# Causal-mask operands rebuilt from half-size picks, and the Pool queue and tile order of the expert tail rescheduled

A Trainium2 kernel in raw Bass, reviewed for correctness before it was run.

## The reference

~~~python
import numpy as np
import jax
import jax.numpy as jnp
def _softmax(x, axis=-1):
    return jax.nn.softmax(x, axis=axis)
def _gelu(x):
    return jax.nn.gelu(x, approximate=True)
def _silu(x):
    return jax.nn.silu(x)
def _sigmoid(x):
    return jax.nn.sigmoid(x)
def _layernorm(x, axis=-1, eps=1e-05):
    m = jnp.mean(x, axis=axis, keepdims=True)
    v = jnp.var(x, axis=axis, keepdims=True)
    return (x - m) / jnp.sqrt(v + eps)
def _scatter_add(tgt, idx, src, axis=0):
    return tgt.at[idx].add(src)
def _segment_sum(src, seg, n):
    return jax.ops.segment_sum(src, seg, n)
kernel_name = 'mk_decoder_preln_d1_seqx_r8_5bb291'
def setup_inputs(seed: int=0):
    np.random.seed(seed)
    _w = jnp.asarray
    def _rec_inputs():
        import jax
        import jax.numpy as jnp
        _rk = jax.random.key(seed)
        x = -0.0002928 + 1 * jax.random.normal(jax.random.fold_in(_rk, 1), (8, 256, 128), jnp.float32)
        _lenS = 256 - jax.random.randint(jax.random.fold_in(_rk, 7), (8,), 0, max(1, 256 // 4) + 1, jnp.int32)
        _lenS2 = 256 - jax.random.randint(jax.random.fold_in(_rk, 8), (8,), 0, max(1, 256 // 4) + 1, jnp.int32)
        _ctx_1024P = jax.random.normal(jax.random.fold_in(_rk, 11), (8, 16, 128), jnp.float32)
        _ctx_1024c = jax.random.dirichlet(jax.random.fold_in(_rk, 511), 0.3 * jnp.ones((16,), jnp.float32), (8, 256))
        _ctx_1024t = jnp.einsum('bsk,bkd->bsd', _ctx_1024c, _ctx_1024P)
        _ctx_1024t = _ctx_1024t * jax.lax.rsqrt(jnp.mean(jnp.square(_ctx_1024t)) + 1e-12) * 0.953939
        ctx_1024 = -1.39393e-06 + 0.999914 * (_ctx_1024t + 0.3 * jax.random.normal(jax.random.fold_in(_rk, 611), (8, 256, 128), jnp.float32))
        return (x, ctx_1024)
    x, ctx_1024 = _rec_inputs()
    def _L0_attn_setup():
        import jax, jax.numpy as jnp
        import numpy as np
        DIM = 128
        HEADS = 16
        DIM_HEAD = 64
        DIM_INNER = HEADS * DIM_HEAD
        SCALE = DIM_HEAD ** (-0.5)
        def rmsnorm(x, w):
            eps = jnp.asarray(jnp.finfo(x.dtype).eps, x.dtype)
            var = jnp.mean(jnp.square(x), axis=-1, keepdims=True)
            return x * jax.lax.rsqrt(var + eps) * w
        key = jax.random.key(seed)
        ks = jax.random.split(key, 6)
        tokens = jax.random.normal(ks[0], (2, 256, DIM), dtype=jnp.float32)
        norm_w = jnp.ones((DIM,), dtype=jnp.float32)
        Wq = jax.random.normal(ks[1], (DIM, DIM_INNER), dtype=jnp.float32) * 0.02
        Wkv = jax.random.normal(ks[2], (DIM, 2 * DIM_INNER), dtype=jnp.float32) * 0.02
        Wout = jax.random.normal(ks[3], (DIM_INNER, DIM), dtype=jnp.float32) * 0.02
        Wg = jax.random.normal(ks[4], (DIM, HEADS), dtype=jnp.float32) * 0.02
        return {'tokens': tokens, 'norm_w': norm_w, 'Wq': Wq, 'Wkv': Wkv, 'Wout': Wout, 'Wg': Wg}
    _L0_attn_all = _L0_attn_setup()
    _L0_attn_in = {k: v for k, v in _L0_attn_all.items() if k in ('norm_w', 'Wq', 'Wkv', 'Wout', 'Wg')}
    del _L0_attn_all
    def _L0_xattn_setup():
        import jax, jax.numpy as jnp
        import numpy as np
        import math
        HIDDEN = 128
        HEADS = 16
        HEAD = HIDDEN // HEADS
        SCALE_BASE = 512.0
        def _gammas(heads):
            return 1.0 - jnp.exp(jnp.linspace(math.log(1.0 / 32.0), math.log(1.0 / 512.0), heads))
        def _xpos(x, downscale):
            S, d = (x.shape[2], x.shape[3])
            half = d // 2
            base_scale = (jnp.arange(0, d, 2, dtype=jnp.float32) + 0.4 * d) / (1.4 * d)
            pos = jnp.arange(S, dtype=jnp.float32)
            scale = base_scale[None, :] ** (pos / SCALE_BASE)[:, None]
            if downscale:
                scale = 1.0 / scale
            inv_freq = 1.0 / 10000.0 ** (jnp.arange(half, dtype=jnp.float32) / half)
            sinusoid = pos[:, None] * inv_freq[None, :]
            sin = jnp.repeat(jnp.sin(sinusoid) * scale, 2, axis=-1)
            cos = jnp.repeat(jnp.cos(sinusoid) * scale, 2, axis=-1)
            x1 = x[..., ::2]
            x2 = x[..., 1::2]
            rot = jnp.stack([-x2, x1], axis=-1).reshape(x.shape)
            return x * cos + rot * sin
        def _decay_mask(S, gammas):
            n = jnp.arange(S)[:, None]
            m = jnp.arange(S)[None, :]
            diff = (n - m).astype(jnp.float32)
            mask = n >= m
            pw = jnp.maximum(diff, 0.0)[None, :, :]
            return jnp.where(mask[None, :, :], gammas[:, None, None] ** pw, 0.0)
        def retention_forward(Q, K, V):
            B, S, _ = Q.shape
            def split(x, hd):
                return x.reshape(B, S, HEADS, hd).transpose(0, 2, 1, 3)
            q = _xpos(split(Q, HEAD), downscale=False)
            k = _xpos(split(K, HEAD), downscale=True)
            v = split(V, HEAD)
            D = _decay_mask(S, _gammas(HEADS).astype(Q.dtype))
            scores = jnp.einsum('bhsd,bhtd->bhst', q, k) * D[None]
            out = jnp.einsum('bhst,bhtd->bhsd', scores, v)
            return out.transpose(0, 2, 1, 3).reshape(B, S, HEADS * HEAD)
        key = jax.random.key(seed)
        kq, kk, kv = jax.random.split(key, 3)
        B, S = (2, 256)
        return {'Q': jax.random.normal(kq, (B, S, HIDDEN), dtype=jnp.float32), 'K': jax.random.normal(kk, (B, S, HIDDEN), dtype=jnp.float32), 'V': jax.random.normal(kv, (B, S, HIDDEN), dtype=jnp.float32)}
    _L0_xattn_all = _L0_xattn_setup()
    _L0_xattn_in = {k: v for k, v in _L0_xattn_all.items() if k in ()}
    del _L0_xattn_all
    def _L0_ffn_setup():
        import jax, jax.numpy as jnp
        import numpy as np
        D = 128
        H = 512
        E = 12
        K = 3
        B, S = (1, 256)
        key = jax.random.key(seed)
        ks = jax.random.split(key, 6)
        scale = 0.02
        x = jax.random.normal(ks[0], (B, S, D), dtype=jnp.float32)
        Wg = jax.random.normal(ks[1], (D, E), dtype=jnp.float32) * scale
        Wup = jax.random.normal(ks[2], (E, D, H), dtype=jnp.float32) * scale
        bup = jax.random.normal(ks[3], (E, H), dtype=jnp.float32) * scale
        Wdown = jax.random.normal(ks[4], (E, H, D), dtype=jnp.float32) * scale
        bdown = jax.random.normal(ks[5], (E, D), dtype=jnp.float32) * scale
        return {'x': x, 'Wg': Wg, 'Wup': Wup, 'bup': bup, 'Wdown': Wdown, 'bdown': bdown}
    _L0_ffn_all = _L0_ffn_setup()
    _L0_ffn_in = {k: v for k, v in _L0_ffn_all.items() if k in ('Wg', 'Wup', 'bup', 'Wdown', 'bdown')}
    del _L0_ffn_all
    return {'x': x, 'ctx_1024': ctx_1024, 'L0_attn_norm_w': _L0_attn_in['norm_w'], 'L0_attn_Wq': _L0_attn_in['Wq'], 'L0_attn_Wkv': _L0_attn_in['Wkv'], 'L0_attn_Wout': _L0_attn_in['Wout'], 'L0_attn_Wg': _L0_attn_in['Wg'], 'L0_ffn_Wg': _L0_ffn_in['Wg'], 'L0_ffn_Wup': _L0_ffn_in['Wup'], 'L0_ffn_bup': _L0_ffn_in['bup'], 'L0_ffn_Wdown': _L0_ffn_in['Wdown'], 'L0_ffn_bdown': _L0_ffn_in['bdown']}
def reference(x, ctx_1024, L0_attn_norm_w, L0_attn_Wq, L0_attn_Wkv, L0_attn_Wout, L0_attn_Wg, L0_ffn_Wg, L0_ffn_Wup, L0_ffn_bup, L0_ffn_Wdown, L0_ffn_bdown):
    import jax
    import jax.numpy as jnp
    def _L0_attn_ref(tokens, norm_w, Wq, Wkv, Wout, Wg):
        import jax, jax.numpy as jnp
        import numpy as np
        DIM = 128
        HEADS = 16
        DIM_HEAD = 64
        DIM_INNER = HEADS * DIM_HEAD
        SCALE = DIM_HEAD ** (-0.5)
        def rmsnorm(x, w):
            eps = jnp.asarray(jnp.finfo(x.dtype).eps, x.dtype)
            var = jnp.mean(jnp.square(x), axis=-1, keepdims=True)
            return x * jax.lax.rsqrt(var + eps) * w
        b, n, _ = tokens.shape
        x = rmsnorm(tokens, norm_w)
        q = x @ Wq
        kv = x @ Wkv
        k, v = jnp.split(kv, 2, axis=-1)
        def split_heads(t):
            return t.reshape(b, n, HEADS, DIM_HEAD).transpose(0, 2, 1, 3)
        q, k, v = map(split_heads, (q, k, v))
        sim = jnp.einsum('bhid,bhjd->bhij', q, k) * SCALE
        causal_mask = jnp.triu(jnp.ones((n, n), dtype=bool), k=1)
        sim = jnp.where(causal_mask, jnp.asarray(-jnp.finfo(sim.dtype).max, sim.dtype), sim)
        attn = jax.nn.softmax(sim, axis=-1)
        out = jnp.einsum('bhij,bhjd->bhid', attn, v)
        gates = jax.nn.sigmoid(x @ Wg)
        gates = gates.transpose(0, 2, 1)[..., None]
        out = gates * out
        out = out.transpose(0, 2, 1, 3).reshape(b, n, DIM_INNER)
        return out @ Wout
    def _L0_xattn_ref(Q, K, V):
        import jax, jax.numpy as jnp
        import numpy as np
        import math
        HIDDEN = 128
        HEADS = 16
        HEAD = HIDDEN // HEADS
        SCALE_BASE = 512.0
        def _gammas(heads):
            return 1.0 - jnp.exp(jnp.linspace(math.log(1.0 / 32.0), math.log(1.0 / 512.0), heads))
        def _xpos(x, downscale):
            S, d = (x.shape[2], x.shape[3])
            half = d // 2
            base_scale = (jnp.arange(0, d, 2, dtype=jnp.float32) + 0.4 * d) / (1.4 * d)
            pos = jnp.arange(S, dtype=jnp.float32)
            scale = base_scale[None, :] ** (pos / SCALE_BASE)[:, None]
            if downscale:
                scale = 1.0 / scale
            inv_freq = 1.0 / 10000.0 ** (jnp.arange(half, dtype=jnp.float32) / half)
            sinusoid = pos[:, None] * inv_freq[None, :]
            sin = jnp.repeat(jnp.sin(sinusoid) * scale, 2, axis=-1)
            cos = jnp.repeat(jnp.cos(sinusoid) * scale, 2, axis=-1)
            x1 = x[..., ::2]
            x2 = x[..., 1::2]
            rot = jnp.stack([-x2, x1], axis=-1).reshape(x.shape)
            return x * cos + rot * sin
        def _decay_mask(S, gammas):
            n = jnp.arange(S)[:, None]
            m = jnp.arange(S)[None, :]
            diff = (n - m).astype(jnp.float32)
            mask = n >= m
            pw = jnp.maximum(diff, 0.0)[None, :, :]
            return jnp.where(mask[None, :, :], gammas[:, None, None] ** pw, 0.0)
        def retention_forward(Q, K, V):
            B, S, _ = Q.shape
            def split(x, hd):
                return x.reshape(B, S, HEADS, hd).transpose(0, 2, 1, 3)
            q = _xpos(split(Q, HEAD), downscale=False)
            k = _xpos(split(K, HEAD), downscale=True)
            v = split(V, HEAD)
            D = _decay_mask(S, _gammas(HEADS).astype(Q.dtype))
            scores = jnp.einsum('bhsd,bhtd->bhst', q, k) * D[None]
            out = jnp.einsum('bhst,bhtd->bhsd', scores, v)
            return out.transpose(0, 2, 1, 3).reshape(B, S, HEADS * HEAD)
        return retention_forward(Q, K, V)
    def _L0_ffn_ref(x, Wg, Wup, bup, Wdown, bdown):
        import jax, jax.numpy as jnp
        import numpy as np
        D = 128
        H = 512
        E = 12
        K = 3
        B, S = (1, 256)
        gate_logits = jnp.einsum('bsd,de->bse', x, Wg)
        topw, sel = jax.lax.top_k(gate_logits, K)
        topw = jax.nn.softmax(topw.astype(jnp.float32), axis=-1).astype(x.dtype)
        cw = jnp.einsum('bsk,bske->bse', topw, jax.nn.one_hot(sel, E, dtype=x.dtype))
        h = jax.nn.gelu(jnp.einsum('bsd,edh->ebsh', x, Wup) + bup[:, None, None, :], approximate=False)
        y = jnp.einsum('ebsh,ehd->ebsd', h, Wdown) + bdown[:, None, None, :]
        return jnp.einsum('bse,ebsd->bsd', cw, y)
    x = x + _L0_attn_ref(_layernorm(x, axis=-1), L0_attn_norm_w, L0_attn_Wq, L0_attn_Wkv, L0_attn_Wout, L0_attn_Wg)
    x = x + _L0_xattn_ref(_layernorm(x, axis=-1), ctx_1024, ctx_1024)
    x = x + _L0_ffn_ref(_layernorm(x, axis=-1), L0_ffn_Wg, L0_ffn_Wup, L0_ffn_bup, L0_ffn_Wdown, L0_ffn_bdown)
    return x
_drawn_inputs = setup_inputs
def setup_inputs(seed=0):
    import zlib
    import numpy as np
    out = dict(_drawn_inputs(seed))
    spreads = {'L0_attn_norm_w': (1.0, 0.6)}
    factors = {'L0_attn_Wq': 8.0,
     'L0_attn_Wkv': 8.0,
     'L0_attn_Wout': 8.0,
     'L0_attn_Wg': 8.0,
     'L0_ffn_Wg': 8.0,
     'L0_ffn_Wup': 8.0,
     'L0_ffn_bup': 64.0,
     'L0_ffn_Wdown': 8.0,
     'L0_ffn_bdown': 200.0}
    for name, (base, spread) in spreads.items():
        noise = np.random.default_rng([zlib.crc32(name.encode()), seed]).standard_normal(out[name].shape)
        drawn = base * np.exp(spread * noise) if base else spread * noise
        out[name] = jnp.asarray(drawn.astype(out[name].dtype))
    for name, factor in factors.items():
        out[name] = (out[name] * factor).astype(out[name].dtype)
    return out
~~~

## The kernel before

This version passed the check below.

Parts that the change does not touch are left out, as marked.

~~~python
from contextlib import ExitStack
import numpy as np
import concourse.bass as bass
from concourse import mybir
F32 = mybir.dt.float32
F32R = mybir.dt.float32r
BF16 = mybir.dt.bfloat16
I32 = mybir.dt.int32
ALU = mybir.AluOpType
ACT = mybir.ActivationFunctionType
AX = mybir.AxisListType
P = 128
B, S, D = 8, 256, 128
T = S // P
NT = B * T
H, DH = 16, 64
PAIRS = H // 2
BLOCKS = 3
RH, RD = 16, 8
HALF = RH * RD * RD // 2
E, HID, TOPK = 12, 512, 3
HC = HID // P
N = B * S
SLOTS = 256
HALVES = SLOTS // P
UNITS = (N * TOPK + E * (P - 1)) // P
EARLY = -(-((B - 2) * S * TOPK - E * (SLOTS - 1)) // SLOTS)
SMALL = E - 1
NEXT = -(-((B - 1) * S * TOPK - E * (SLOTS - 1)) // SLOTS)
LATE = -(-(UNITS - HALVES * NEXT - SMALL) // HALVES)
BIG = NEXT + LATE
PLAIN = NEXT
TILES = BIG + SMALL
DEPTH = 6
CAP = N + SLOTS
PAD = 2 * S + SLOTS
ROWS = E * CAP + SLOTS
ROW = D + 2
SKIP = 1 << 20
FOUT = 4
SCALE = DH ** -0.5
NEG = -3.0e38
FOUND = 3.0e38
LN_EPS = 1e-5
RMS_EPS = float(np.finfo(np.float32).eps)
ROOTS = "natural_log_exp_and_others"
GELUS = "gelu_and_others"
INPUT_SHIFT, RESIDUAL_SHIFT = 20, 40
MAX8 = 8
LGW = E + MAX8
def retention_tables():
# ... lines 52 to 59 left out
    sign = np.tile([-1.0, 1.0], half)
# ... lines 61 to 69 left out
def decoder(nc, x, ctx, norm_w, wq, wkv, wout, wg, f_wg, f_wup, f_bup, f_wdown, f_bdown, tables, out):
    with ExitStack() as stack:
        def sb(name, shape, dt=F32):
            return stack.enter_context(nc.sbuf_tensor(name, shape, dt))
        def bank(name):
            return stack.enter_context(nc.psum_tensor(name, [P, 512], F32))
        def sem(name):
            return stack.enter_context(nc.semaphore(name))
        x_all = sb("x_all", [P, NT, D])
        wq_sb = sb("wq_sb", [P, H * DH])
        wkv_sb = sb("wkv_sb", [P, 2 * H * DH])
        wout_sb = sb("wout_sb", [P, PAIRS, D])
        wg_sb = sb("wg_sb", [P, H])
# ... lines 83 to 85 left out
        bup_sb = sb("bup_sb", [P, E, HC])
        bup_rows = sb("bup_rows", [E * HC, P])
        xT_hi = sb("xT_hi", [P, S], F32R)
        xT_lo = sb("xT_lo", [P, S], F32R)
        xN = sb("xN", [P, S])
        xN_hi = sb("xN_hi", [P, S], F32R)
        xN_lo = sb("xN_lo", [P, S], F32R)
        qk = sb("qk", [P, 2, S])
        ident = sb("ident", [P, P])
        ident16 = sb("ident16", [P, P], BF16)
        mask16 = sb("mask16", [P, 2, P], BF16)
        ident16x = sb("ident16x", [P, P], BF16)
        mask16x = sb("mask16x", [P, 2, P], BF16)
        tri = sb("tri", [P, P])
        ones = sb("ones", [P, P])
        tri_r = sb("tri_r", [P, P], F32R)
        ones_r = sb("ones_r", [P, P], F32R)
        st6 = sb("st6", [P, NT, 6])
        mv = sb("mv", [P, NT, 2])
        rs1 = sb("rs1", [P, NT])
        ms = sb("ms", [P, NT])
        nwt = sb("nwt", [P, NT])
# ... lines 108 to 203 left out
        with ExitStack() as first:
            def early(name, shape):
                return first.enter_context(nc.sbuf_tensor(name, shape, F32R))
# ... lines 207 to 224 left out
        sc = stack.enter_context(nc.psum_tensor("sc", [P, 3, 512], F32))
# ... lines 226 to 249 left out
        FIRST, OTHERS = slice(0, P), slice(P, H * DH)
        LAST_CHAIN = 3
        def score_bank(w, h):
            return 1 if h else 2 * w
        def score_place(w, h):
# ... lines 255 to 259 left out
        dispatched, padded, ld_y = sem("dispatched"), sem("padded"), [sem(f"ld_y{c}") for c in range(NT // FOUT)]
        consts = sem("consts")
        consts_v = sem("consts_v")
        tables_ready = sem("tables_ready")
        pe_bup, a_bup, a_wqk = sem("pe_bup"), sem("a_bup"), sem("a_wqk")
        stat1 = sem("stat1")
        pe_S, pe_T, pe_PV, pe_Z, pe_XT, pe_G, pe_V, pe_OUT, pe_RET, pe_XN, pe_LG = (
            sem(n) for n in ("pe_S", "pe_T", "pe_PV", "pe_Z", "pe_XT", "pe_G", "pe_V", "pe_OUT",
                             "pe_RET", "pe_XN", "pe_LG"))
        v_nm, v_split, v_xlo, v_rg, v_norm, v_V, v_x1, v_x2, v_xn2, v_ret, v_xc3, v_xn3, v_lg, v_dl, v_xrn, v_chain = (
            sem(n) for n in ("v_nm", "v_split", "v_xlo", "v_rg", "v_norm", "v_V", "v_x1", "v_x2", "v_xn2", "v_ret", "v_xc3", "v_xn3",
                             "v_lg", "v_dl", "v_xrn", "v_chain"))
        a_P, a_PA, a_qk, a_hi_wv, a_PT, a_V, a_xT, a_xN, a_ge, a_xn3T, a_el = (
            sem(n) for n in ("a_P", "a_PA", "a_qk", "a_hi_wv", "a_PT", "a_V", "a_xT", "a_xN", "a_ge", "a_xn3T", "a_el"))
        a_kv, v_kv = sem("a_kv"), sem("v_kv")
        v_mean2, a_log1, a_guess1 = sem("v_mean2"), sem("a_log1"), sem("a_guess1")
        v_var, a_log, a_guess = sem("v_var"), sem("a_log"), sem("a_guess")
        p_kv, p_q, p_sum, p_ret, p_pack, p_keep, p_cell, p_chain = (
            sem(n) for n in ("p_kv", "p_q", "p_sum", "p_ret", "p_pack", "p_keep", "p_cell", "p_chain"))
        pe_CNT, v_hit, v_filled, v_slot, v_pad, v_first, v_next, v_plan, v_fin = (sem(n) for n in ("pe_CNT", "v_hit", "v_filled", "v_slot", "v_pad", "v_first", "v_next", "v_plan", "v_fin"))
        f_row = sem("f_row")
        f_T, f_hi, f_w, f_xg, f_up, f_gelu, f_dn, f_y, f_out = (
            sem(n) for n in ("f_T", "f_hi", "f_w", "f_xg", "f_up", "f_gelu", "f_dn", "f_y", "f_out"))
        xs = nc.dram_tensor("tokens_by_expert", (ROWS, ROW), F32, kind="Internal").ap()
        ys = nc.dram_tensor("results_by_token", (TOPK * N, D), F32, kind="Internal").ap()
        def at(b, per, k):
            if isinstance(b, tuple):
                return b[0] * per + (b[1] * per + k)
# ... lines 288 to 291 left out
        def back(b):
            return (b[0], b[1] - 1) if isinstance(b, tuple) else b - 1
        def after(b):
            return (b[0], b[1] + 1) if isinstance(b, tuple) else b + 1
# ... lines 296 to 304 left out
        def _(sp):
            x_v = x.rearrange("b (t p) d -> p (b t) d", p=P)
            sp.dma_start(x_all[:, 0:T, :], x_v[:, 0:T, :]).then_inc(ld_x, 16)
            sp.dma_start(wkv_sb[:, 0:H * DH], wkv[:, 0:H * DH]).then_inc(ld_wk, 16)
            sp.dma_start(wkv_sb[:, H * DH:], wkv[:, H * DH:]).then_inc(ld_wv, 16)
            sp.dma_start(x_all[:, T:NT, :], x_v[:, T:NT, :]).then_inc(ld_xs, 16)
            sp.dma_start(tab[:, :, :, :], tables).then_inc(ld_tab, 16)
# ... lines 312 to 320 left out
            with sp.Fori(0, B - 1) as i:
                sp.wait_ge(p_kv, at((i, 1), T, 0))
                sp.dma_start(ctx_b[:, :, :], ctx_v[bass.ds(i + 1, 1)].rearrange("a p t d -> p (a t) d")).then_inc(ld_ctx, 16)
            def load(n):
# ... lines 325 to 360 left out
            for c in range(NT // FOUT):
                for k in range(TOPK):
                    n = slice(c * FOUT, (c + 1) * FOUT)
                    sp.dma_start(y3[c][:, k, :, :], y_v[:, k, n, :]).then_inc(ld_y[c], 16)
            out_v = out.rearrange("b (t p) d -> p (b t) d", p=P)
            for c in range(NT // FOUT):
                n = slice(c * FOUT, (c + 1) * FOUT)
                sp.wait_ge(f_out, c + 1)
                sp.dma_start(out_v[:, n, :], x_all[:, n, :]).then_inc(stored, 16)
            sp.wait_ge(stored, 16 * (NT // FOUT))
            for u in range(DEPTH):
                sp.wait_ge(scattered[u], results_before(TILES + (u - TILES) % DEPTH))
        @block.gpsimd
        def _(pool):
            pool.memset(ident[:, :], 0.0).then_inc(p_chain, 1)
            pool.wait_ge(p_chain, 1)
            pool.affine_select(out=ident[:, :], in_=ident[:, :], compare_op=ALU.not_equal, fill=1.0, base=0,
                               pattern=[[-1, P]], channel_multiplier=1).then_inc(consts, 1)
            pool.memset(ident16[:, :], 0.0).then_inc(p_chain, 1)
            pool.memset(mask16[:, :, :], 0.0).then_inc(p_chain, 1)
            pool.memset(tri[:, :], 1.0).then_inc(p_chain, 1)
            pool.memset(tri16[:, :], 1.0).then_inc(p_chain, 1)
            pool.memset(upto[:, :, :], 1.0).then_inc(p_chain, 1)
            pool.wait_ge(p_chain, 6)
            pool.affine_select(out=ident16[:, :], in_=ident16[:, :], compare_op=ALU.not_equal, fill=1.0, base=0,
                               pattern=[[-1, P]], channel_multiplier=1).then_inc(consts, 1)
            pool.affine_select(out=mask16[:, :, :], in_=mask16[:, :, :], compare_op=ALU.is_ge, fill=NEG, base=0,
                               pattern=[[0, 2], [-1, P]], channel_multiplier=1).then_inc(consts, 1)
            for m in (tri, tri16):
                pool.affine_select(out=m[:, :], in_=m[:, :], compare_op=ALU.is_ge, fill=0.0, base=0,
                                   pattern=[[1, P]], channel_multiplier=-1).then_inc(consts, 1)
            exact = dict(allow_small_or_imprecise_dtypes=True)
            pool.iota(region[:, :], [[CAP, E]], base=0, channel_multiplier=0, **exact).then_inc(tables_ready, 1)
            pool.iota(steps256[:, :], [[SLOTS, N // SLOTS]], base=0, channel_multiplier=0, **exact).then_inc(tables_ready, 1)
            pool.iota(steps128[:, :], [[P, N // P]], base=0, channel_multiplier=0, **exact).then_inc(tables_ready, 1)
            pool.iota(tau[:, :], [[1, LATE]], base=0, channel_multiplier=0, **exact).then_inc(tables_ready, 1)
            pool.iota(result_row[:, :, :], [[P, T], [N, TOPK]], base=0, channel_multiplier=1).then_inc(tables_ready, 1)
            pool.memset(padding[:, :, 0:D], 0.0)
            pool.memset(padding[:, :, D + 1:ROW], 0.0).then_inc(tables_ready, 1)
            pool.iota(padding[:, :, D:D + 1].bitcast(I32), [[0, PAD // P], [0, 1]], base=SKIP, channel_multiplier=0).then_inc(tables_ready, 1)
            pool.affine_select(out=upto[:, :, :], in_=upto[:, :, :], compare_op=ALU.is_ge, fill=0.0, base=0,
                               pattern=[[1, E], [-1, E]], channel_multiplier=0).then_inc(tables_ready, 1)
            pool.wait_ge(tables_ready, 7)
            pool.dma_start(xs[E * CAP:ROWS, :].rearrange("(a p) w -> p a w", p=P), padding[:, 0:SLOTS // P, :]).then_inc(dispatched, 16)
            pool.memset(spare_p[:, :], 0.0).then_inc(p_cell, 1)
            pool.wait_ge(ld_tab, 16)
            pool.wait_ge(v_split, 5)
            LINKS = 3 + 1 + 3
            BASE = 6
            def rotate(b, link0, src, dst, which):
                c, s = tab[:, 2 * which], tab[:, 2 * which + 1]
                def pairs(a):
                    return a.rearrange("p t (n two) -> p t n two", two=2)
                pool.tensor_tensor(kq1[:, :, :], src[:, :, :], c, ALU.mult).then_inc(p_chain, 1)
                for a, o in ((0, 1), (1, 0)):
                    pool.tensor_tensor(pairs(kq2[:, :, :])[:, :, :, a], pairs(src[:, :, :])[:, :, :, o],
                                       pairs(s)[:, :, :, a], ALU.mult).then_inc(p_chain, 1)
                pool.wait_ge(p_chain, at(b, LINKS, BASE + link0 + 3))
                return pool.tensor_tensor(dst[:, :, :], kq1[:, :, :], kq2[:, :, :], ALU.add)
            def keys(b, at_b, link0):
                pool.wait_ge(ld_ctx, at(b, 16, 16))
                rotate(at_b, link0, ctx_b, kt, 1).then_inc(p_chain, 1)
            def outer(b):
                wait(pool, pe_RET, at(b, 4, 0))
                keys(b, b, 0)
                pool.wait_ge(p_chain, at(b, LINKS, BASE + 4))
                for t in range(T):
                    products(t, kv).then_inc(p_kv, 1)
            def products(t, into):
                k = kt[:, t, :].rearrange("p (h d) -> p h d", h=RH)
# ... lines 431 to 433 left out
            def retained(b, t):
                for half in range(2):
# ... lines 436 to 438 left out
                    pr = prod[:, half, :].rearrange("p (n d) -> p n d", d=RD)
                    pool.tensor_tensor(q4, pr[:, :, 0:4], pr[:, :, 4:8], ALU.add).then_inc(p_sum, 1)
                    pool.wait_ge(p_sum, at(b, 8, n + 1))
                    pool.tensor_tensor(q2, q4[:, :, 0:2], q4[:, :, 2:4], ALU.add).then_inc(p_sum, 1)
                    pool.wait_ge(p_sum, at(b, 8, n + 2))
                    pool.tensor_tensor(ret[:, t, half * 64:(half + 1) * 64], q2[:, :, 0], q2[:, :, 1], ALU.add).then_inc(p_ret, 1)
            def queries(b, link0=4):
                if b == B - 2:
                    pool.wait_ge(p_chain, at(b, LINKS, BASE + link0))
                pool.wait_ge(v_xn2, at(b, 1, 1))
                rotate(b, link0, xn2, qt, 0).then_inc(p_q, 1)
            def carry(n):
                return pool.tensor_tensor(spare_p[:, n:n + 1], tri[:, 0:1], tri[:, 0:1], ALU.mult)
            def pack(b):
                pool.wait_ge(v_xn3, at(b, 1, 1))
                wait(pool, dispatched, at(b, 16 * T * TOPK, 16))
                carry(0)
                for t in range(T):
                    ins = pool.tensor_copy(packed[:, t, :, 0:D], bc(xn3[:, t, :], 1, TOPK))
                ins.then_inc(p_pack, 1)
            def send(b, n):
                t, k = divmod(n, TOPK)
                pool.indirect_dma_start(
                    out=xs, out_offset=bass.IndirectOffsetOnAxis(ap=slot_i[:, t, k:k + 1], axis=0),
                    in_=packed[:, t, k, :], in_offset=None).then_inc(dispatched, 16)
            def begin(b):
                if b == B - 2:
                    pool.wait_ge(padded, E * 16)
                pool.wait_ge(v_slot, at(b, 1, 1))
                pool.wait_ge(p_pack, at(b, 1, 1))
                carry(1)
            def dispatch(b):
                begin(b)
                for n in range(T * TOPK):
                    send(b, n)
            def keep(b):
                pool.wait_ge(v_x2, at(b, 1, 1))
                carry(2)
                pool.tensor_copy(x_all[:, bass.ds(tile_of(b, 0), T), :], x2b[:, :, :]).then_inc(p_keep, 1)
            def first_half(b, cur):
                begin(b)
                send(b, 0)
                pool.wait_ge(v_norm, at(cur, PAIRS, 1))
                carry(4)
                send(b, 1)
                pool.wait_ge(v_nm, at(cur, PAIRS, 4))
                carry(5)
                send(b, 2)
            def batch(b, older):
                queries(b)
# ... lines 489 to 503 left out
            queries(B - 2, 8)
            send(B - 3, 3)
            retained(B - 2, 0)
            send(B - 3, 4)
            retained(B - 2, 1)
            send(B - 3, 5)
            products(0, kv_last).then_inc(p_kv, 1)
            keep(B - 2)
            products(1, kv_last).then_inc(p_kv, 1)
            pack(B - 2)
            def scatter(n):
                u = n % DEPTH
                pool.wait_ge(p_cell, n + 1)
                pool.wait_ge(f_y, n + 1)
                carry(3).then_inc(p_cell, 1)
                for a in range(halves(n)):
                    pool.indirect_dma_start(
                        out=ys, out_offset=bass.IndirectOffsetOnAxis(ap=row_i[:, u, a:a + 1], axis=0),
                        in_=y_sb[:, u, a, :], in_offset=None,
                        bounds_check=TOPK * N - 1, oob_is_err=False).then_inc(scattered[u], 16)
            begin(B - 2)
            for n in range(3):
                send(B - 2, n)
            queries(B - 1)
            send(B - 2, 3)
            retained(B - 1, 0)
            scatter(0)
            send(B - 2, 4)
            keep(B - 1)
            send(B - 2, 5)
            scatter(1)
            pack(B - 1)
            dispatch(B - 1)
            for n in range(2, TILES):
                scatter(n)
        @block.scalar
        def _(act):
            act.preload_act_table_set(ROOTS)
            act.dma_start(wq_sb[:, :], wq).then_inc(ld_wq, 16)
            act.dma_start(normw_sb[:, :], norm_w.rearrange("(p a) -> p a", a=1)).then_inc(ld_n, 16)
            act.dma_start(wg_sb[:, :], wg).then_inc(ld_g, 16)
            def high_q(c):
# ... lines 546 to 571 left out
            def probs(b, s):
                act.wait_ge(v_nm, at(b, PAIRS, s + 1))
                w = s % 2
                for h in (1, 0):
# ... lines 576 to 578 left out
                    act.activation(p_sb[:, w, h, P:3 * P], sc[:, k, 0:S], ACT.Exp, bias=nmx[:, w, 1, n:n + 1],
                                   accum_out=total[:, w, 1, h:h + 1]).then_inc(a_PA if h else a_P, 1)
            def pT_out(b, s):
                act.wait_ge(pe_T, at(b, PAIRS, s + 1))
# ... lines 583 to 586 left out
            def v_out(b, n, src, t, half):
                act.wait_ge(pe_V, at(b, 4, n))
                act.activation(v_sb[:, t, half * 8:half * 8 + 8, 0:DH], src[:, :].rearrange("p (h d) -> p h d", h=8), ACT.Copy).then_inc(a_V, 1)
            def kv_high(b, t):
                act.wait_ge(p_kv, at(b, T, t + 1))
                act.activation(kv_hi[:, t, :, :], kv[:, t, :, :], ACT.Copy).then_inc(a_kv, 1)
            def step(cur, prev, nxt, s):
# ... lines 594 to 636 left out
            high_k(OTHERS)
            qk_out(0, 0)
            next_x(0)
            act.wait_ge(ld_wv, 16)
            act.activation(wv_hi[:, :], wkv_sb[:, H * DH:], ACT.Copy).then_inc(a_hi_wv, 1)
            for s in range(PAIRS):
                if s == 4:
                    act.wait_ge(pe_bup, 1)
                    act.activation(bup_sb[:, :, :].rearrange("p e c -> p (e c)"), xb[:, 0:E * HC], ACT.Copy).then_inc(a_bup, 1)
                    act.wait_ge(consts, 5)
                    act.wait_ge(consts_v, 1)
                    act.activation(tri_r[:, :], tri[:, :], ACT.Copy)
                    act.activation(ones_r[:, :], ones[:, :], ACT.Copy)
                step(0, None, 1, s)
                if s == 1:
                    first_root(1, T, NT)
            with act.Fori(0, B - 2) as i:
                for s in range(PAIRS):
                    step((i, 1), (i, 0), (i, 2), s)
            for s in range(PAIRS):
                step(B - 1, B - 2, None, s)
            expert = {}
            def gelu(n):
                for j in range(2):
                    act.wait_ge(f_up, 2 * n + j + 1)
                    w = halves(n) * P
                    for m in range(2):
# ... lines 664 to 666 left out
                    ins.then_inc(f_gelu, 1)
            def up_high(n):
                table, k = place_of(n)
                if n == BIG:
# ... lines 671 to 679 left out
                if n < BIG:
                    act.activation(wup_full(n) if plain(n) else wup_hi[:, n % 2, :], wup_all[:, bass.ds(expert[n], 1), :].rearrange("p a n -> p (a n)"), ACT.Copy).then_inc(f_w, 1)
            def tokens_high(n):
                act.wait_ge(f_T, n + 1)
                to = xgT_full if plain(n) else xgT_hi
                act.activation(to[:, n % 2, 0:halves(n) * P], ffn_T[:, 0:halves(n) * P], ACT.Copy).then_inc(f_hi, 1)
            def tile(n):
                if n == 0:
                    up_high(1)
                    tokens_high(1)
                    root(B - 1, 0)
                    act.preload_act_table_set(GELUS)
                    gelu(0)
                    return
                if n + 1 in (EARLY, NEXT):
                    gelu(n)
                    up_high(n + 1)
                    tokens_high(n + 1)
                    return
                if n + 1 < TILES:
                    up_high(n + 1)
                    tokens_high(n + 1)
                gelu(n)
            up_high(0)
            tokens_high(0)
            pT_out(B - 1, PAIRS - 1)
            for n in range(LAST_CHAIN):
# ... lines 707 to 717 left out
        def _(pe):
            pe.wait_ge(consts, 1)
            def x_T(b):
                pe.wait_ge(v_xrn, at(b, 1, 1))
# ... lines 722 to 728 left out
            def qk_of(b, s, nxt):
# ... lines 730 to 738 left out
                if s == 3:
                    pe.wait_ge(v_V, at(b, 2, 1))
                c = slice(s * P, (s + 1) * P)
                for n in range(2):
                    ins = split_product(zb[:, n * S:(n + 1) * S], (wqk_hi[:, n, c], wqk_lo[:, n, c]),
                                        (xT_hi[:, :], xT_lo[:, :]) if s else (xN_hi[:, :], xN_lo[:, :]), True)
                ins.then_inc(pe_Z, 1)
            def scores(b, s):
                w = s % 2
                wait(pe, a_P, at(b, PAIRS, s - 1))
                if b == 0 and s == 0:
                    pe.wait_ge(consts, 5)
                    pe.wait_ge(consts_v, 5)
                for n in range(2):
                    for h in range(2):
                        if h and n == 0:
                            wait(pe, a_PA, at(b, PAIRS, s))
                        own, mask = (ident16, mask16) if h == n else (ident16x, mask16x)
                        r = slice(h * DH, (h + 1) * DH)
                        pe.matmul(sc[:, score_bank(w, h), P:P + S].rearrange("p (a j) -> p a j", a=2), own[r, :],
                                  mask[r, :, :], start=(n == 0), stop=False, skip_group_check=True)
                pe.wait_ge(a_qk, at(b, PAIRS, s + 1))
                for t, o, n in ((1, 0, S), (0, S, P)):
                    for h in range(2):
                        r = slice(h * DH, (h + 1) * DH)
                        ins = pe.matmul(sc[:, score_bank(w, h), o:o + n], qk[r, 0, t * P:(t + 1) * P], qk[r, 1, 0:n],
                                        start=False, stop=(t == 0), skip_group_check=True)
                ins.then_inc(pe_S, 1)
            def turn(b, s):
                pe.wait_ge(a_P, at(b, PAIRS, s + 1))
# ... lines 769 to 804 left out
            def values(b, prev):
# ... lines 806 to 808 left out
                for n, (dst, t, half) in enumerate(plan):
# ... lines 810 to 817 left out
                    c, k = slice(t * P, (t + 1) * P), slice(half * 512, half * 512 + 512)
                    split_product(dst[:, :], (xT_hi[:, c], xT_lo[:, c]), (wv_hi[:, k], wv_lo[:, k]), True).then_inc(pe_V, 1)
            def project(cur, b, pairs):
                pe.wait_ge(a_bup, 1)
# ... lines 822 to 831 left out
            def state(b, t, half):
# ... lines 833 to 840 left out
                if b == B - 1:
                    if n == 0:
                        pe.wait_ge(p_kv, at(b, T, T))
                    if t:
                        pe.matmul(o[:, :], ones[:, :], kv_last[:, 0, half, :], start=True, stop=False)
                    pe.matmul(o[:, :], tri[:, :], kv_last[:, t, half, :], start=(t == 0), stop=True).then_inc(pe_RET, 1)
                    return
                if half == 0:
# ... lines 849 to 864 left out
            def counts(cur, b):
# ... lines 866 to 872 left out
                pe.matmul(o[2], ones16[:, :], hit16[:, 0, :], start=True, stop=False)
                pe.matmul(o[2], ones16[:, :], hit16[:, 1, :], start=False, stop=True).then_inc(pe_CNT, 1)
            def step(cur, prev, nxt, older, s):
                if cur is not None:
# ... lines 877 to 919 left out
            for s in range(1, PAIRS):
                step(B - 1, B - 2, None, None, s)
            def turn_tokens(n):
                u = n % DEPTH
                pe.wait_ge(ld_e[u], (n // DEPTH + 1) * 16)
# ... lines 925 to 931 left out
            def up(n):
# ... lines 933 to 939 left out
                for k in range(HC):
                    c = slice(k * P, (k + 1) * P)
                    if plain(n):
# ... lines 943 to 945 left out
                        if k % 2:
                            ins.then_inc(f_up, 1)
                        continue
                    ins = split_product(ffn_up[n % 2][k // 2][:, (k % 2) * SLOTS:(k % 2 + 1) * SLOTS],
                                        (wup_hi[:, n % 2, c], wup_lo[:, n % 2, c]),
                                        (xgT_hi[:, n % 2, :], xgT_lo[:, n % 2, :]), True)
                    if k % 2:
                        ins.then_inc(f_up, 1)
            def down(n):
                if n == 0:
# ... lines 956 to 965 left out
                pe.wait_ge(f_gelu, 2 * (n + 1))
                wait(pe, f_y, n if n == 1 else n - 1)
                if n == 2:
                    pe.wait_ge(v_ret, B * 4)
# ... lines 970 to 984 left out
            state(b, 0, 1)
            turn_tokens(2)
            down(0)
            up(1)
            state(b, 1, 0)
            state(b, 1, 1)
            turn_tokens(3)
            down(1)
            up(2)
            ffn_in(b)
            logits(b)
            down(2)
            counts(None, b)
            for n in range(LAST_CHAIN, TILES):
                fresh = n + 1 in (EARLY, NEXT)
                if n + 1 < TILES and not fresh:
                    turn_tokens(n + 1)
                up(n)
                if n > LAST_CHAIN:
                    down(n - 1)
                if fresh:
                    turn_tokens(n + 1)
            down(TILES - 1)
        @block.vector
        def _(dve):
            for k, shift in enumerate((INPUT_SHIFT, RESIDUAL_SHIFT)):
                dve.memset(unshift[:, k:k + 1], -0.5 * shift * float(np.log(2.0)))
            dve.memset(ones[:, :], 1.0).then_inc(consts_v, 1)
            dve.memset(base[:, E:E + 1], float(E * CAP))
            dve.memset(lg[:, :, E:LGW], NEG).then_inc(consts_v, 1)
            dve.memset(pick[:, :, TOPK:MAX8], NEG).then_inc(consts_v, 1)
            dve.memset(ones16[:, :], 1.0).then_inc(consts_v, 1)
            dve.wait_ge(consts, 3)
            LEFT, RIGHT = slice(0, DH), slice(DH, P)
            for a, z in ((LEFT, RIGHT), (RIGHT, LEFT)):
                dve.tensor_copy(ident16x[a, :], ident16[z, :])
                ins = dve.tensor_copy(mask16x[a, :, :], mask16[z, :, :])
            ins.then_inc(consts_v, 1)
            def refine(link, out_, val, y, n):
                a, t = nwa[:, 0:n], nwt[:, 0:n]
                link(dve.scalar_tensor_tensor(a, y, -0.5, y, ALU.mult, ALU.mult))
                link(dve.scalar_tensor_tensor(t, a, 1.0, val, ALU.mult, ALU.mult))
                link(dve.scalar_tensor_tensor(out_, t, 1.5, y, ALU.add, ALU.mult))
            n1 = [0]
            def link1(ins):
                n1[0] += 1
                ins.then_inc(stat1, 1)
# ... lines 1032 to 1049 left out
            CHAIN = 32
            sent = [0]
            def chain(i=None):
                def link(ins, carry=False):
                    sent[0] += 1
                    ins.then_inc(v_chain, 1)
                    dve.wait_ge(v_chain, sent[0] if i is None else i * CHAIN + sent[0])
                    if carry:
                        dve.memset(spare[:, :], 0.0)
# ... lines 1059 to 1066 left out
            def maxima(b, s):
                dve.wait_ge(pe_S, at(b, PAIRS, s + 1))
                w = s % 2
                dve.tensor_reduce(nmx[:, w, 0, :], sc[:, w:w + 2, S:S + P], AX.X, ALU.max, negate=True)
                dve.tensor_reduce(nmx[:, w, 1, :], sc[:, w:w + 2, 0:S], AX.X, ALU.max, negate=True).then_inc(v_nm, 1)
            def x_low(b):
                dve.wait_ge(a_xN, at(b, 1, 1))
                dve.tensor_tensor(xN_lo[:, :], xN[:, :], xN_hi[:, :], ALU.subtract).then_inc(v_xlo, 1)
            def ratio(b, s, link):
# ... lines 1076 to 1081 left out
                dve.tensor_tensor(rg[:, s % 2, :, :].rearrange("p t (h d) -> p t h d", h=2), bc(rr[:, :, :], 3, DH),
                                  bc(gate[:, :, 2 * s:2 * s + 2], 3, DH), ALU.mult).then_inc(v_rg, 1)
            def scale_out(b, s):
                dve.wait_ge(pe_PV, at(b, PAIRS, s + 1))
                dve.tensor_tensor(oT[:, s, :, :], ob[:, 0:S].rearrange("p (t i) -> p t i", t=T),
                                  pT[:, s % 2, :, BLOCKS * P:], ALU.mult).then_inc(v_norm, 1)
            def v_out(b, n, src, t, half):
                dve.wait_ge(pe_V, at(b, 4, n))
                dve.tensor_copy(v_sb[:, t, half * 8:half * 8 + 8, 0:DH], src[:, :].rearrange("p (h d) -> p h d", h=8)).then_inc(v_V, 1)
            def centre(link, src, dst, variance):
                for t in range(T):
# ... lines 1093 to 1116 left out
            def read_state(b, t, half):
                n = 2 * t + half
                dve.wait_ge(pe_RET, at(b, 4, n + 1))
                if n == 0:
                    dve.wait_ge(p_q, at(b, 1, 1))
                if n >= 2:
                    dve.wait_ge(p_ret, at(b, 4, n - 1))
                q = qt[:, t, half * 64:(half + 1) * 64].rearrange("p (h d) -> p h d", h=8)
                dve.tensor_tensor(prod[:, half, :].rearrange("p (h e d) -> p h e d", h=8, e=RD),
# ... lines 1126 to 1129 left out
            def second_residual(b, link):
                dve.wait_ge(p_ret, at(b, 4, 4 if b != B - 1 else 2))
                for t in range(T):
                    ins = dve.scalar_tensor_tensor(x2b[:, t, :], ret[:, t, :], brs[:, t:t + 1], x1b[:, t, :], ALU.mult, ALU.add)
# ... lines 1134 to 1140 left out
            def route_a(b, link):
                dve.wait_ge(pe_LG, at(b, 1, 1))
                dve.tensor_tensor(lg[:, :, 0:E], xb[:, 0:T * E].rearrange("p (t e) -> p t e", t=T),
                                  bc(brs3[:, :], 2, E), ALU.mult).then_inc(v_lg, 1)
                dve.wait_ge(consts_v, 3)
                dve.wait_ge(v_lg, at(b, 1, 1))
                for t in range(T):
# ... lines 1148 to 1249 left out
            dve.wait_ge(a_hi_wv, 1)
            dve.tensor_tensor(wv_lo[:, :], wkv_sb[:, H * DH:], wv_hi[:, :], ALU.subtract).then_inc(v_split, 1)
            dve.wait_ge(ld_xs, 16)
            n1[0] += 1
# ... lines 1254 to 1264 left out
            M = N // SLOTS
# ... lines 1266 to 1281 left out
            def early_plan(part, link):
# ... lines 1283 to 1291 left out
                if part == 2:
                    first_rows(link, whole[:, :], SLOTS)
                    experts_past(link, EARLY)
                    tile_rows(link, EARLY, first_plan, SLOTS).then_inc(v_first, 1)
            def later_plan(part, link):
                if part == 0:
# ... lines 1298 to 1304 left out
                if part == 2:
                    experts_past(link, NEXT - EARLY)
                    tile_rows(link, NEXT - EARLY, next_plan, SLOTS).then_inc(v_next, 1)
                if part == 3:
                    take(link, NEXT - EARLY)
# ... lines 1310 to 1354 left out
            def tokens(n):
# ... lines 1356 to 1369 left out
                if n >= BIG:
                    dve.wait_ge(f_up, 2 * (n - 1))
                    dve.tensor_copy(wup_full(n), wup_all[:, bass.ds(expert[n], 1), :].rearrange("p a n -> p (a n)")).then_inc(f_xg, 1)
                elif n >= PLAIN:
# ... lines 1374 to 1381 left out
                dve.tensor_copy(weight[:, u, a], xg[:, u, a, D + 1]).then_inc(f_row, 1)
            def results(n):
                u = n % DEPTH
                if n == 0:
# ... lines 1386 to 1424 left out
            scale_third()
            results(1)
            route_b(b, link)
            route_c(b, link)
            later_plan(3, link)
            tokens(4)
            results(2)
            late_plan(0, link)
            for n in range(LAST_CHAIN + 1, TILES):
                fresh = n + 1 in (EARLY, NEXT)
                if fresh:
                    results(n - 1)
                if n + 1 < TILES:
                    tokens(n + 1)
                if n in (LAST_CHAIN + 1, LAST_CHAIN + 2):
                    late_plan(n - LAST_CHAIN, link)
                if EARLY <= n < EARLY + 7:
                    late_small_plan(n - EARLY, link)
                if not fresh:
                    results(n - 1)
            results(TILES - 1)
            fin = [0]
            def linkp(ins):
                fin[0] += 1
                ins.then_inc(v_fin, 1)
                dve.wait_ge(v_fin, fin[0])
            dve.wait_ge(p_keep, B)
            for c in range(NT // FOUT):
                dve.wait_ge(ld_y[c], 16 * TOPK)
                n = slice(c * FOUT, (c + 1) * FOUT)
                for k in range(TOPK):
                    ins = dve.tensor_tensor(x_all[:, n, :], x_all[:, n, :], y3[c][:, k, :, :], ALU.add)
# ... lines 1457 to 1459 left out
_INS = ['x', 'ctx_1024', 'L0_attn_norm_w', 'L0_attn_Wq', 'L0_attn_Wkv', 'L0_attn_Wout', 'L0_attn_Wg', 'L0_ffn_Wg',
        'L0_ffn_Wup', 'L0_ffn_bup', 'L0_ffn_Wdown', 'L0_ffn_bdown']
def kernel(**inputs):
# ... lines 1463 to 1469 left out
    for name, a in arrays.items():
        args.append(nc.dram_tensor(name, a.shape, mybir.dt.from_np(a.dtype), kind="ExternalInput").ap())
    args.append(nc.dram_tensor("out_0", (B, S, D), F32, kind="ExternalOutput").ap())
# ... lines 1473 to 1476 left out
~~~

## The change

The causal mask is added to the scores by two half-width matmuls per head, each covering 64 key columns. They use one small selector `pick16` and one small triangle `mask16`, built on 64 partitions and copied to the other 64. In the expert tail, the last batch's dispatch and the result scatters on the Pool queue are paced by `f_up`, and the `carry(3)`/`p_cell` chain is dropped. The special order for the first tile of a new plan (`fresh`) is removed, so every tile follows the same software pipeline on PE, ACT and DVE.

~~~diff
--- before.py
+++ after.py
@@ -91,12 +91,10 @@
         xN_hi = sb("xN_hi", [P, S], F32R)
         xN_lo = sb("xN_lo", [P, S], F32R)
         qk = sb("qk", [P, 2, S])
         ident = sb("ident", [P, P])
-        ident16 = sb("ident16", [P, P], BF16)
-        mask16 = sb("mask16", [P, 2, P], BF16)
-        ident16x = sb("ident16x", [P, P], BF16)
-        mask16x = sb("mask16x", [P, 2, P], BF16)
+        pick16 = sb("pick16", [P, 2, P], BF16)
+        mask16 = sb("mask16", [P, 2, 2, DH], BF16)
         tri = sb("tri", [P, P])
         ones = sb("ones", [P, P])
         tri_r = sb("tri_r", [P, P], F32R)
         ones_r = sb("ones_r", [P, P], F32R)
@@ -273,10 +271,10 @@
             sem(n) for n in ("a_P", "a_PA", "a_qk", "a_hi_wv", "a_PT", "a_V", "a_xT", "a_xN", "a_ge", "a_xn3T", "a_el"))
         a_kv, v_kv = sem("a_kv"), sem("v_kv")
         v_mean2, a_log1, a_guess1 = sem("v_mean2"), sem("a_log1"), sem("a_guess1")
         v_var, a_log, a_guess = sem("v_var"), sem("a_log"), sem("a_guess")
-        p_kv, p_q, p_sum, p_ret, p_pack, p_keep, p_cell, p_chain = (
-            sem(n) for n in ("p_kv", "p_q", "p_sum", "p_ret", "p_pack", "p_keep", "p_cell", "p_chain"))
+        p_kv, p_q, p_sum, p_ret, p_pack, p_keep, p_chain = (
+            sem(n) for n in ("p_kv", "p_q", "p_sum", "p_ret", "p_pack", "p_keep", "p_chain"))
         pe_CNT, v_hit, v_filled, v_slot, v_pad, v_first, v_next, v_plan, v_fin = (sem(n) for n in ("pe_CNT", "v_hit", "v_filled", "v_slot", "v_pad", "v_first", "v_next", "v_plan", "v_fin"))
         f_row = sem("f_row")
         f_T, f_hi, f_w, f_xg, f_up, f_gelu, f_dn, f_y, f_out = (
             sem(n) for n in ("f_T", "f_hi", "f_w", "f_xg", "f_up", "f_gelu", "f_dn", "f_y", "f_out"))
@@ -375,18 +373,23 @@
             pool.memset(ident[:, :], 0.0).then_inc(p_chain, 1)
             pool.wait_ge(p_chain, 1)
             pool.affine_select(out=ident[:, :], in_=ident[:, :], compare_op=ALU.not_equal, fill=1.0, base=0,
                                pattern=[[-1, P]], channel_multiplier=1).then_inc(consts, 1)
-            pool.memset(ident16[:, :], 0.0).then_inc(p_chain, 1)
-            pool.memset(mask16[:, :, :], 0.0).then_inc(p_chain, 1)
+            pool.memset(pick16[0:DH, :, :], 0.0).then_inc(p_chain, 1)
+            pool.memset(mask16[0:DH, :, :, :], 0.0).then_inc(p_chain, 1)
             pool.memset(tri[:, :], 1.0).then_inc(p_chain, 1)
             pool.memset(tri16[:, :], 1.0).then_inc(p_chain, 1)
             pool.memset(upto[:, :, :], 1.0).then_inc(p_chain, 1)
             pool.wait_ge(p_chain, 6)
-            pool.affine_select(out=ident16[:, :], in_=ident16[:, :], compare_op=ALU.not_equal, fill=1.0, base=0,
-                               pattern=[[-1, P]], channel_multiplier=1).then_inc(consts, 1)
-            pool.affine_select(out=mask16[:, :, :], in_=mask16[:, :, :], compare_op=ALU.is_ge, fill=NEG, base=0,
-                               pattern=[[0, 2], [-1, P]], channel_multiplier=1).then_inc(consts, 1)
+            for n, start in ((0, 0), (1, DH - 1)):
+                pool.affine_select(out=pick16[0:DH, n, :], in_=pick16[0:DH, n, :], compare_op=ALU.not_equal, fill=1.0, base=start,
+                                   pattern=[[-1, P]], channel_multiplier=1).then_inc(p_chain, 1)
+            pool.wait_ge(p_chain, 8)
+            pool.affine_select(out=pick16[0:DH, 1, :], in_=pick16[0:DH, 1, :], compare_op=ALU.is_ge, fill=1.0, base=-DH,
+                               pattern=[[1, P]], channel_multiplier=DH).then_inc(consts, 1)
+            for n in range(2):
+                pool.affine_select(out=mask16[0:DH, n, :, :], in_=mask16[0:DH, n, :, :], compare_op=ALU.is_ge, fill=NEG, base=-n,
+                                   pattern=[[0, 2], [-1, DH]], channel_multiplier=1).then_inc(consts, 1)
             for m in (tri, tri16):
                 pool.affine_select(out=m[:, :], in_=m[:, :], compare_op=ALU.is_ge, fill=0.0, base=0,
                                    pattern=[[1, P]], channel_multiplier=-1).then_inc(consts, 1)
             exact = dict(allow_small_or_imprecise_dtypes=True)
@@ -401,13 +404,13 @@
             pool.affine_select(out=upto[:, :, :], in_=upto[:, :, :], compare_op=ALU.is_ge, fill=0.0, base=0,
                                pattern=[[1, E], [-1, E]], channel_multiplier=0).then_inc(tables_ready, 1)
             pool.wait_ge(tables_ready, 7)
             pool.dma_start(xs[E * CAP:ROWS, :].rearrange("(a p) w -> p a w", p=P), padding[:, 0:SLOTS // P, :]).then_inc(dispatched, 16)
-            pool.memset(spare_p[:, :], 0.0).then_inc(p_cell, 1)
+            pool.memset(spare_p[:, :], 0.0)
             pool.wait_ge(ld_tab, 16)
             pool.wait_ge(v_split, 5)
             LINKS = 3 + 1 + 3
-            BASE = 6
+            BASE = 8
             def rotate(b, link0, src, dst, which):
                 c, s = tab[:, 2 * which], tab[:, 2 * which + 1]
                 def pairs(a):
                     return a.rearrange("p t (n two) -> p t n two", two=2)
@@ -466,12 +469,8 @@
                     pool.wait_ge(padded, E * 16)
                 pool.wait_ge(v_slot, at(b, 1, 1))
                 pool.wait_ge(p_pack, at(b, 1, 1))
                 carry(1)
-            def dispatch(b):
-                begin(b)
-                for n in range(T * TOPK):
-                    send(b, n)
             def keep(b):
                 pool.wait_ge(v_x2, at(b, 1, 1))
                 carry(2)
                 pool.tensor_copy(x_all[:, bass.ds(tile_of(b, 0), T), :], x2b[:, :, :]).then_inc(p_keep, 1)
@@ -510,13 +509,16 @@
             products(0, kv_last).then_inc(p_kv, 1)
             keep(B - 2)
             products(1, kv_last).then_inc(p_kv, 1)
             pack(B - 2)
+            def ups_ahead(n):
+                ahead = 4 if n < 8 else 3
+                return 2 * (n + ahead + 1)
             def scatter(n):
                 u = n % DEPTH
-                pool.wait_ge(p_cell, n + 1)
                 pool.wait_ge(f_y, n + 1)
-                carry(3).then_inc(p_cell, 1)
+                if 2 <= n < 14:
+                    pool.wait_ge(f_up, ups_ahead(n))
                 for a in range(halves(n)):
                     pool.indirect_dma_start(
                         out=ys, out_offset=bass.IndirectOffsetOnAxis(ap=row_i[:, u, a:a + 1], axis=0),
                         in_=y_sb[:, u, a, :], in_offset=None,
@@ -530,11 +532,15 @@
             scatter(0)
             send(B - 2, 4)
             keep(B - 1)
             send(B - 2, 5)
+            pack(B - 1)
             scatter(1)
-            pack(B - 1)
-            dispatch(B - 1)
+            begin(B - 1)
+            for n in range(T * TOPK):
+                if n in (2, 4):
+                    pool.wait_ge(f_up, 2 * (n // 2 + 4))
+                send(B - 1, n)
             for n in range(2, TILES):
                 scatter(n)
         @block.scalar
         def _(act):
@@ -642,9 +648,9 @@
             for s in range(PAIRS):
                 if s == 4:
                     act.wait_ge(pe_bup, 1)
                     act.activation(bup_sb[:, :, :].rearrange("p e c -> p (e c)"), xb[:, 0:E * HC], ACT.Copy).then_inc(a_bup, 1)
-                    act.wait_ge(consts, 5)
+                    act.wait_ge(consts, 6)
                     act.wait_ge(consts_v, 1)
                     act.activation(tri_r[:, :], tri[:, :], ACT.Copy)
                     act.activation(ones_r[:, :], ones[:, :], ACT.Copy)
                 step(0, None, 1, s)
@@ -690,13 +696,8 @@
                     root(B - 1, 0)
                     act.preload_act_table_set(GELUS)
                     gelu(0)
                     return
-                if n + 1 in (EARLY, NEXT):
-                    gelu(n)
-                    up_high(n + 1)
-                    tokens_high(n + 1)
-                    return
                 if n + 1 < TILES:
                     up_high(n + 1)
                     tokens_high(n + 1)
                 gelu(n)
@@ -746,18 +747,17 @@
             def scores(b, s):
                 w = s % 2
                 wait(pe, a_P, at(b, PAIRS, s - 1))
                 if b == 0 and s == 0:
-                    pe.wait_ge(consts, 5)
+                    pe.wait_ge(consts, 6)
                     pe.wait_ge(consts_v, 5)
                 for n in range(2):
                     for h in range(2):
                         if h and n == 0:
                             wait(pe, a_PA, at(b, PAIRS, s))
-                        own, mask = (ident16, mask16) if h == n else (ident16x, mask16x)
                         r = slice(h * DH, (h + 1) * DH)
-                        pe.matmul(sc[:, score_bank(w, h), P:P + S].rearrange("p (a j) -> p a j", a=2), own[r, :],
-                                  mask[r, :, :], start=(n == 0), stop=False, skip_group_check=True)
+                        pe.matmul(sc[:, score_bank(w, h), P:P + S].rearrange("p (a j) -> p a j", a=2)[:, :, n * DH:(n + 1) * DH],
+                                  pick16[r, n, :], mask16[r, n, :, :], start=(n == 0), stop=False, skip_group_check=True)
                 pe.wait_ge(a_qk, at(b, PAIRS, s + 1))
                 for t, o, n in ((1, 0, S), (0, S, P)):
                     for h in range(2):
                         r = slice(h * DH, (h + 1) * DH)
@@ -995,16 +995,13 @@
             logits(b)
             down(2)
             counts(None, b)
             for n in range(LAST_CHAIN, TILES):
-                fresh = n + 1 in (EARLY, NEXT)
-                if n + 1 < TILES and not fresh:
+                if n + 1 < TILES:
                     turn_tokens(n + 1)
                 up(n)
                 if n > LAST_CHAIN:
                     down(n - 1)
-                if fresh:
-                    turn_tokens(n + 1)
             down(TILES - 1)
         @block.vector
         def _(dve):
             for k, shift in enumerate((INPUT_SHIFT, RESIDUAL_SHIFT)):
@@ -1013,14 +1010,11 @@
             dve.memset(base[:, E:E + 1], float(E * CAP))
             dve.memset(lg[:, :, E:LGW], NEG).then_inc(consts_v, 1)
             dve.memset(pick[:, :, TOPK:MAX8], NEG).then_inc(consts_v, 1)
             dve.memset(ones16[:, :], 1.0).then_inc(consts_v, 1)
-            dve.wait_ge(consts, 3)
-            LEFT, RIGHT = slice(0, DH), slice(DH, P)
-            for a, z in ((LEFT, RIGHT), (RIGHT, LEFT)):
-                dve.tensor_copy(ident16x[a, :], ident16[z, :])
-                ins = dve.tensor_copy(mask16x[a, :, :], mask16[z, :, :])
-            ins.then_inc(consts_v, 1)
+            dve.wait_ge(consts, 4)
+            dve.tensor_copy(pick16[DH:P, :, :], pick16[0:DH, :, :])
+            dve.tensor_copy(mask16[DH:P, :, :, :], mask16[0:DH, :, :, :]).then_inc(consts_v, 1)
             def refine(link, out_, val, y, n):
                 a, t = nwa[:, 0:n], nwt[:, 0:n]
                 link(dve.scalar_tensor_tensor(a, y, -0.5, y, ALU.mult, ALU.mult))
                 link(dve.scalar_tensor_tensor(t, a, 1.0, val, ALU.mult, ALU.mult))
@@ -1430,19 +1424,15 @@
             tokens(4)
             results(2)
             late_plan(0, link)
             for n in range(LAST_CHAIN + 1, TILES):
-                fresh = n + 1 in (EARLY, NEXT)
-                if fresh:
-                    results(n - 1)
                 if n + 1 < TILES:
                     tokens(n + 1)
                 if n in (LAST_CHAIN + 1, LAST_CHAIN + 2):
                     late_plan(n - LAST_CHAIN, link)
                 if EARLY <= n < EARLY + 7:
                     late_small_plan(n - EARLY, link)
-                if not fresh:
-                    results(n - 1)
+                results(n - 1)
             results(TILES - 1)
             fin = [0]
             def linkp(ins):
                 fin[0] += 1
~~~

## The check

The check is the build for the chip, then a run in the instruction-level simulator with its race detector on. The run must end, and the outputs must be finite and agree with the reference within bounds. The ways it can end:

A. it passes
B. a data race: two accesses to the same memory (SBUF, PSUM or DRAM) that nothing orders, a PSUM bank conflict among them
C. a semaphore race: a wait that different increments can meet, or an increment or clear that is not ordered with a wait and can change what the wait sees
D. deadlock or hang: instructions wait on each other for ever, whether the build finds the cycle, the simulator stops, or the run times out
E. NaN or inf turns up in an output or on the way
F. wrong values: finite, but they differ from the reference by more than the check allows
G. a read of memory that was never written or still holds another tile's data, or an access out of bounds
H. the build refuses the kernel: no space, an operand or instruction that the hardware rules do not allow, or a check of the builder such as low-precision accumulation
I. the chip stops the program with an error

## The review, before the run

**Mask algebra.** For n=0, `pick16[k,0,i]` is 1 at i=k (k<64), and `mask16[k,0,:,j]` is NEG where k-j<0. Columns 0..63 are therefore masked exactly where i<j, and rows 64..127 get 0.

For n=1, base 63 puts a 1 at i=63+k. The next select, `base=-DH`, `channel_multiplier=DH`, fills k=0 for i<64 and keeps every k≥1. `mask16[0,1]` is all NEG (-1-jj<0), and row k is NEG where jj>k-1. Rows 0..63 are fully masked, row 64+m is masked for jj>m, and row 127 is untouched. Each row is picked at most once, so NEG is never doubled and stays finite.

**PSUM bits.** `start=(n == 0)` now writes only half of the mask columns. The n=1 matmul uses start=False on the other half, so it needs their bits clear. The Trainium skill's PSUM page says a first matmul clears the whole 2 KiB bank on the quadrants it writes. The old version already relied on this: the t=1 score matmul writes columns 0..127, which no start matmul touched. The output [128,2,64] matches `mask16[r, n, :, :]`, and the two heads use different banks.

**Constants and semaphores.**
- `consts`: ident 1, pick16 1, mask16 2, tri and tri16 2, which makes 6. ACT and PE wait for 6. DVE waits for 4, which covers both mask halves.
- The n=0 pick increments only `p_chain`. Pool waits for `p_chain` 8 before the select that raises `consts`, so DVE's wait covers it.
- `p_chain`: 1+5 memsets plus 2 selects gives 8, and `BASE = 8` matches.
- `consts_v`: four memsets plus the last copy gives 5, as PE expects. The pick16 copy precedes the signalling copy on the same engine.
- Both halves are written before PE reads: partitions 0..63 by Pool, 64..127 by DVE.

**Dropping `p_cell`.** It ordered successive writes to `spare_p[:, 3:4]`, which are gone. The data needs only `f_y`, still waited before each indirect DMA. `carry(0)`, `carry(1)` and the rest never waited on `p_cell`, so their order after the memset is unchanged.

**New waits, with numbers.** EARLY=7, NEXT=PLAIN=10, BIG=24, TILES=35, DEPTH=6. `f_up` reaches 2(m+1) after up(m).
- Last dispatch: n=2 waits for 10 (up(4)) and n=4 for 12 (up(5)). Before up(5), PE runs turn_tokens(6), still an EARLY tile that needs nothing from batch B-1.
- scatter(n), n=2..7, waits for up(n+4). PE runs turn_tokens(n+5) first. Its slot was tile n-1's, and scatter(n-1) is already issued. PE's down(n+2) needs DVE to have passed results(n), which scatter(n) has already waited for; for n=6 and 7 `f_xg` needs results(n+1) too, behind tokens(n+3), which needs scatter(n-3) at most.
- scatter(n), n=8..13, waits for up(n+3), which is looser. The largest wait is 34, against a final 70.
- turn_tokens(10) blocks up(9) until batch B-1 is dispatched. That dispatch needs only up(5), so no cycle forms.
- `pack(B - 1)` before scatter(1) needs `v_xn3` and the B-2 sends. DVE calls `scale_third()` before `results(1)`, and neither needs scatter(1).

**Removing `fresh`.** At n=6 and n=9, ACT, PE and DVE take the order used for every other tile, and all three change together. ACT's gelu(n-1) wait already frees the two-slot buffers before tokens_high(n+1). Per-semaphore increment order is unchanged, but for `v_chain` on DVE.

**Least trust.** The first place is the switch from `wup_full`/`xgT_full` to `wup_hi`/`xgT_hi` at tile 10. The old order happened to write tile 10's buffers after gelu(9); now they are written while up(9) may still read slot 1. Their allocation is left out, but the indices `n % 2` and DVE's wait `2 * (n - 1)` point to the same two-slot scheme, and tile 10 uses slot 0. The second place is the indirect DMAs that now follow a wait directly. The padding DMA on the same queue already follows `tables_ready` that way, though it is not indirect. Leftover uses of `ident16` or `dispatch` in unseen lines would stop the build.

Chances: A 81%, B 6%, C 1%, D 4%, E 1%, F 3%, G 1%, H 2%, I 1%.
Forecast: A

## The result

The version passed the check. It also gave the right result on a Trainium2 chip.

## Why

**Mask operands.** Each of the 128 rows is picked at most once per half.
- For n=0, `pick16` has a one at i=k, so rows 0 to 63 take `mask16` row k, which is NEG where j>k.
- For n=1, `base=start` with 63 puts the one at i=63+k. Row 64+m therefore takes mask row m+1, and `base=-n` makes that row NEG where jj>m.
- The select with `base=-DH` and `channel_multiplier=DH` fills only partition 0, for i below 64, and that mask row is all NEG. Rows 0 to 63 thus lose keys 64 to 127, and row 127 is picked by nothing.

Had a row been picked twice, two values of -3.0e38 would have summed past the fp32 range to -inf. Had `base=-n` been left at 0, rows 0 to 126 would each have seen one key too many.

**PSUM bits.** `start=(n == 0)` now writes only the first 64 columns of each block, but the Trainium skill's PSUM page says that it clears the bits of the whole bank on the quadrants written. The n=1 matmul finds clear bits and overwrites, and the score matmuls then add to both halves. If the n=1 matmul had also carried start, it would have cleared the bits of the n=0 columns. The score matmul would have overwritten that half of the mask: finite but wrong values.

**Order of the constants.** `consts` rises once for ident, once for `pick16`, twice for `mask16` and twice for tri and tri16. DVE's wait for 4 thus covers all that it copies. The n=0 pick raises only `p_chain`, but `pool.wait_ge(p_chain, 8)` stands before the increment that DVE counts. PE waits for `consts` 6 and `consts_v` 5, so both partition halves are written before the first mask matmul. `BASE = 8` keeps the later `p_chain` waits in step with the two added increments. With 6 left there, those waits would have passed two increments early.

**Pool waits on PE.** EARLY is 7, NEXT 10, BIG 24, TILES 35 and DEPTH 6.

In Pool's code the B-1 sends come before `scatter(2)`. The third and the fifth of them stand behind waits for `f_up` 10 and 12, that is, up(4) and up(5). On PE, `turn_tokens(6)` stands just before `up(5)`. Tile 6 is an EARLY tile, and its slot 0 belonged to tile 0, whose scatter Pool issued earlier.

`scatter(n)` for n from 2 to 7 waits for up(n+4). PE runs `turn_tokens(n + 5)` before that, in the slot of tile n-1, whose scatter Pool has already issued. For n from 8 to 13 the wait is for up(n+3), and from n=14 there is none.

With `ahead` at 5, PE would first need tile n+6, in tile n's own slot, while the scatter of tile n stood behind the wait. That would be a cycle if the load of tile n+6 waited for that scatter. The waits in `load` lie in lines left out, and the case was not run.

**The removed `fresh` order.** `turn_tokens(10)` now stands before `up(9)`, and by the formula for NEXT tile 10 may need batch B-1. The last `f_up` wait among the sends of that batch is met by up(5), so they do not wait for up(9). On ACT, `tokens_high(n + 1)` follows gelu(n-1), which waited for up(n-1), the last reader of the same slot, since n+1 and n-1 have the same parity.

**Dropping `p_cell`.** It ordered repeated writes of one `spare_p` column, and those writes are gone. The data of the scatter is still ordered by `pool.wait_ge(f_y, n + 1)`.

**Not settled.** The allocation of `wup_full` and `xgT_full` and the waits in `load` and, but for one, in `tokens` are not visible. For those places the clean pass with the race detector decides, not a printed line. No timing is shown, so nothing says whether the pacing helps.

## On a chip

The simulator follows the written-bits of PSUM within its own run, while the skill's PSUM page says that the chip keeps the bits left by earlier kernels; the code covers this by opening each score bank with `start=(n == 0)`. The run on a Trainium2 chip gave the right result. Whether DMA and engine timing could vary enough there to expose an order that the simulator did not take rests on nothing shown.

## The review in hindsight

The forecast was right. The deciding steps were the row-by-row account of `pick16` and `mask16`, the point that the n=1 half "needs their bits clear" and gets that from the whole-bank clear, and the count that `scatter(n)` asks for up(n+4) while PE's slot in that trip "was tile n-1's".

There is one small gap. For the B-1 dispatch the review checked only that tile 6 is an EARLY tile. It did not check that slot 0 was free, although `scatter(0)` stands earlier in Pool's code and closes the point.

It did not say that one tile more in `ahead` reaches the scatter's own slot. The doubt over `wup_full` and `xgT_full` was fairly placed, since the lines that would close it are left out.

## What to carry to other kernels

When a queue is slowed by waiting on another engine's progress, list what that engine must do before the awaited step, and check that none of it needs work that stands behind the wait; count in slots of the ring as well as in tiles. When a full-width opening matmul is split by columns, let only the first one on each bank and quadrant carry the start flag, since on trn2 it clears the whole bank on the quadrants it writes. When constants are rebuilt in more steps, recount every threshold on the semaphores they raise, including offsets such as `BASE` used much later.
